# A change to a kernel

A Trainium2 kernel in raw Bass. Each change is traced through the code before it is run; then its result is given, and at the end why.

## The inputs

From the reference program:

~~~python
kernel_name = 'mk_seq_preln_d1_jaxref_r8_cdaf72'
_drawn_inputs = setup_inputs
def setup_inputs(seed: int=0):
    np.random.seed(seed)
    _w = jnp.asarray
    def _L0_attn_setup():
        import jax, jax.numpy as jnp
        import numpy as np
        E = 128
        H = 16
        HD = E // H
        MAX_REL = 20
        key = jax.random.key(seed)
        ks = jax.random.split(key, 12)
        B, S = (4, 128)
        def lin_w(k):
            return jax.random.normal(k, (E, E), dtype=jnp.float32) * (1.0 / np.sqrt(E))
        return {'hidden_states': jax.random.normal(ks[0], (B, S, E), dtype=jnp.float32), 'Wq': lin_w(ks[1]), 'bq': jnp.zeros((E,), jnp.float32), 'Wk': lin_w(ks[2]), 'bk': jnp.zeros((E,), jnp.float32), 'Wv': lin_w(ks[3]), 'bv': jnp.zeros((E,), jnp.float32), 'Wo': lin_w(ks[4]), 'bo': jnp.zeros((E,), jnp.float32), 'rel_k': jax.random.uniform(ks[5], (2 * MAX_REL + 1, HD), jnp.float32, -0.24, 0.24), 'rel_v': jax.random.uniform(ks[6], (2 * MAX_REL + 1, HD), jnp.float32, -0.24, 0.24)}
    _L0_attn_in = _L0_attn_setup()
    def _L0_ffn_setup():
        import jax, jax.numpy as jnp
        import numpy as np
        DIM = 128
        HIDDEN = 384
        SCALE = 1.0 / 127.0
        def _dequant(w_int, dtype):
            return w_int.astype(dtype) * jnp.asarray(SCALE, dtype)
        key = jax.random.key(seed)
        k_x, k_g, k_u, k_d = jax.random.split(key, 4)
        x = jax.random.normal(k_x, (4, 256, DIM), dtype=jnp.float32)
        w_gate = jax.random.randint(k_g, (HIDDEN, DIM), -127, 128, dtype=jnp.int32)
        w_up = jax.random.randint(k_u, (HIDDEN, DIM), -127, 128, dtype=jnp.int32)
        w_down = jax.random.randint(k_d, (DIM, HIDDEN), -127, 128, dtype=jnp.int32)
        return {'x': x, 'w_gate': w_gate, 'w_up': w_up, 'w_down': w_down}
    _L0_ffn_in = _L0_ffn_setup()
    _d = {'L0_attn_hidden_states': _L0_attn_in['hidden_states'], 'L0_attn_Wq': _L0_attn_in['Wq'], 'L0_attn_bq': _L0_attn_in['bq'], 'L0_attn_Wk': _L0_attn_in['Wk'], 'L0_attn_bk': _L0_attn_in['bk'], 'L0_attn_Wv': _L0_attn_in['Wv'], 'L0_attn_bv': _L0_attn_in['bv'], 'L0_attn_Wo': _L0_attn_in['Wo'], 'L0_attn_bo': _L0_attn_in['bo'], 'L0_attn_rel_k': _L0_attn_in['rel_k'], 'L0_attn_rel_v': _L0_attn_in['rel_v'], 'L0_ffn_w_gate': _L0_ffn_in['w_gate'], 'L0_ffn_w_up': _L0_ffn_in['w_up'], 'L0_ffn_w_down': _L0_ffn_in['w_down']}
    _x0 = _d['L0_attn_hidden_states']
    _d['L0_attn_hidden_states'] = jax.random.normal(jax.random.fold_in(jax.random.key(seed), 1), (16, 512, 128), dtype=_x0.dtype)
    del _x0
    return _d
def setup_inputs(seed=0):
    import zlib
    import numpy as np
    out = dict(_drawn_inputs(seed))
    spreads = {'L0_attn_bq': (0.0, 0.53),
     'L0_attn_bk': (0.0, 0.8),
     'L0_attn_bv': (0.0, 0.1),
     'L0_attn_bo': (0.0, 0.1)}
    factors = {'L0_attn_rel_k': 2.784}
    for name, (base, spread) in spreads.items():
        noise = np.random.default_rng([zlib.crc32(name.encode()), seed]).standard_normal(out[name].shape)
        drawn = base * np.exp(spread * noise) if base else spread * noise
        out[name] = jnp.asarray(drawn.astype(out[name].dtype))
    for name, factor in factors.items():
        out[name] = (out[name] * factor).astype(out[name].dtype)
    return out
~~~

## The kernel

This version passes the check below. Parts that the changes do not touch are left out, as marked.

~~~python
from contextlib import ExitStack
import numpy as np
import concourse.bass as bass
from concourse import mybir
F32 = mybir.dt.float32
BF16 = mybir.dt.bfloat16
# ... lines 7 to 13 stand in the diff
H, HD = 16, 8
REL = 20
NREL = 2 * REL + 1
T = S // P
U = B * T
F = 384
FC = F // P
EPS = 1e-5
SLOTS = 6
# ... lines 23 to 25 left out
OPR = SLOTS * HD
# ... lines 27 to 29 left out
HG = 8
NG = H // HG
SUB = T * NG
QB = 2
# ... lines 34 to 37 left out
CW = -(-REL // WB) * WB
V16 = 16
NQ4 = 4
ZLO_0 = P + REL - QB
ZLO_W = ZLO_0 + P
ZHI_0 = -QB
ZHI_W = ZHI_0 + REL + P
EXT_0 = 176
EXT = 2 * EXT_0 + 1
VW = 2 * T * H * V16
VGW = VW + 4 * T * H
# ... lines 49 to 53 left out
class At:
# ... lines 55 to 57 left out
    def plus(self, n):
        return At(self.it, self.c + n, self.per, self.total)
    def count(self, each=1, extra=0):
        return self.it * (self.per * each) + (self.c * each + extra)
    def even(self, n):
        return self.it * (self.per // (2 * n)) + self.c // (2 * n)
    def exists(self):
        return not self.fixed or 0 <= self.it * self.per + self.c < self.total
    def since(self, n):
        return not self.fixed or self.it * self.per + self.c >= n
# ... lines 68 to 75 left out
class Memory:
    def __init__(self, nc, ctx):
        self.nc, self.ctx = nc, ctx
    def sb(self, name, shape, dt=F32):
        return self.ctx.enter_context(self.nc.sbuf_tensor(name, shape, dt))
    def ps(self, name, shape, dt=F32):
        return self.ctx.enter_context(self.nc.psum_tensor(name, shape, dt))
    def sem(self, name):
        return self.ctx.enter_context(self.nc.semaphore(name))
def setup_constants(nc, m, k, d):
    s_ld, s_id, s_z, s_vg, s_v = (m.sem("su_" + n) for n in ("loaded", "pool", "zero", "values", "vector"))
    ones = m.sb("su_ones", [P, P])
    wgi = m.sb("su_wgi", [P, F], I32)
    wui = m.sb("su_wui", [P, F], I32)
    wdi = m.sb("su_wdi", [P, FC, P], I32)
# ... lines 91 to 97 left out
    loads = []
    def toeplitz_k(dst, width, origin):
        for j in range(QB):
            src = bass.AP(d["rkx"].tensor, EXT_0 - origin - j, [[0, SLOTS], [EXT, HD], [1, width]])
            loads.append((dst[QROW * j:QROW * j + OPR, :], src))
    def toeplitz_v(dst, nq, first):
        src = bass.AP(d["rvx"].tensor, (EXT_0 + first) * HD, [[HD, P], [1, nq * HD]])
        loads.append((dst, src))
    toeplitz_k(z[:, 0:ZLO_W], ZLO_W, ZLO_0)
    toeplitz_k(z[:, ZLO_W:], ZHI_W, ZHI_0)
    for j in range(QB):
        loads += [(rkj[QROW * j:QROW * j + OPR, :], d["rkj"]), (slot[QROW * j:QROW * j + OPR, :], d["slot"])]
# ... lines 110 to 112 left out
    for n in ("wq", "wk", "wv", "wo"):
        loads.append((k[n][:, :], d[n]))
    loads += [(wgi[:, :], d["wg"]), (wui[:, :], d["wu"]), (wdi[:, :, :], d["wd"].rearrange("(c p) e -> p c e", p=P)),
              (k["bq"][:, :], d["bq"]), (bkc[:, :], d["bk"]), (rkc[:, :], d["rkh"]),
# ... lines 117 to 119 left out
    with nc.Block() as block:
        @block.sync
        def _(sp):
            sp.wait_ge(s_z, 1)
            for dst, src in loads:
                sp.dma_start(dst, src).then_inc(s_ld, 16)
        @block.gpsimd
        def _(pool):
            n = 0
            def link(ins):
                nonlocal n
                n += 1
                ins.then_inc(s_id, 1)
                pool.wait_ge(s_id, n)
            link(nc.gpsimd.memset(ones[:, :], 1.0))
            link(nc.gpsimd.memset(k["ident"][:, :], 0.0))
            link(nc.gpsimd.affine_select(out=k["ident"][:, :], in_=k["ident"][:, :], compare_op=ALU.not_equal, fill=1.0,
# ... lines 137 to 144 left out
            for p in range(2):
                nc.gpsimd.memset(k["q"][p][:, :, :], 0.0)
                nc.gpsimd.memset(k["qd"][p][:, :, :], 0.0)
                nc.gpsimd.memset(k["vg"][p][:, 0:VW], 0.0).then_inc(s_vg, 1)
        @block.scalar
        def _(act):
            act.wait_ge(s_id, 1)
# ... lines 152 to 157 stand in the diff
            def link(ins):
                nonlocal n
                n += 1
                ins.then_inc(s_v, 1)
                dve.wait_ge(s_v, n)
            for tile in (z, rkj, slot):
# ... lines 164 to 167 left out
            dve.wait_ge(s_ld, 16 * len(loads))
            dve.wait_ge(s_id, 3 + 2 * WR + 1)
            link(nc.vector.tensor_scalar(z[:, 0:ZLO_W], z[:, 0:ZLO_W], rkj[:, 0:1], None, ALU.subtract))
            link(nc.vector.tensor_scalar(z[:, ZLO_W:], z[:, ZLO_W:], rkj[:, 1:2], None, ALU.subtract))
            for part in range(PARTS):
                link(nc.vector.tensor_copy(zp[:, :], z[:, :]))
                if part == 0:
                    link(nc.vector.tensor_scalar(k["z"][:, :], zp[:, :], slot[:, 0:1], None, ALU.mult))
                else:
                    link(nc.vector.scalar_tensor_tensor(out=k["z"][:, :], in0=zp[:, :], scalar=slot[:, part:part + 1],
                                                        in1=k["z"][:, :], op0=ALU.mult, op1=ALU.add))
                if part < PARTS - 1:
                    link(nc.vector.tensor_tensor(z[:, :], z[:, :], zp[:, :], ALU.subtract))
            for name, nq, side in (("tvd", P, 0), ("tvm", CW, 0), ("tvp", CW, 1)):
                v = k[name][:, :].rearrange("p (q d) -> p q d", d=HD)
                link(nc.vector.tensor_tensor(v, v, bc(rvb[:, side, :], 1, nq), ALU.subtract))
            link(nc.vector.tensor_tensor(k["bk0"][:, :], bkc[:, :], rkc[:, 0:1], ALU.add))
            for side in range(2):
                link(nc.vector.tensor_tensor(k["bv2"][:, side, :].rearrange("p (h d) -> p h d", d=HD),
                                             bvb[:, :].rearrange("p (h d) -> p h d", d=HD),
                                             bc(rvb[:, side, :], 1, H), ALU.add))
            link(nc.vector.tensor_reduce(hm[:, :], k["ident"][:, :].rearrange("p (d h) -> p h d", h=H), AX_X, ALU.add))
            link(nc.vector.tensor_scalar(rkd[:, :], rkc[:, :], rkc[:, 0:1], None, ALU.subtract))
            link(nc.vector.tensor_scalar(k["relend"][:, :], hm[:, :], rkd[:, NREL - 1:NREL], None, ALU.mult))
            for i in range(2):
                link(nc.vector.tensor_tensor(k["relbd"][:, i, :].rearrange("p (h r) -> p h r", h=H),
                                             bc(rkd[:, 1 + REL * i:1 + REL * (i + 1)], 1, H),
# ... lines 195 to 203 stand in the diff
            link(nc.vector.memset(k["eps"][:, :], EPS))
            link(nc.vector.memset(k["root"][:, :], -0.5))
            link(nc.vector.memset(k["one"][:, :], 1.0))
def layernorm_statistics(nc, x, tmp, link, s_var):
    for t in range(T):
        ins = nc.vector.bn_stats(tmp["st"][:, t, :], x[:, t, :])
    link(ins)
    nc.vector.memset(tmp["gap"][:, :], 0.0)
    for t in range(T):
        ins = nc.vector.bn_aggr(tmp["mv"][:, t, :], tmp["st"][:, t, :])
    ins.then_inc(s_var, 1)
def inverse_deviation(nc, pool, k, tmp, at, s_var, s_eps, s_rstd):
    pool.wait_ge(s_var, at.count(1, 1))
# ... lines 217 to 225 stand in the diff
    for name, dst, slots_of in (("kop", k["k"][p], K_SLOT), ("qop", k["q"][p], Q_SLOT)):
        for part, slots in slots_of.items():
            src = d[name][bass.ds(batch, 1), part].rearrange("o (d h) t -> (o d) h t", h=H)
            if name == "qop":
                sp.dma_start(dst[slots[0] * HD:(slots[-1] + 1) * HD, :, :], bc(src, 0, len(slots))).then_inc(k["kq_in"][p], 16)
            else:
                for n in slots:
                    sp.dma_start(dst[n * HD:(n + 1) * HD, :, :], src).then_inc(k["kq_in"][p], 16)
def stage_project(nc, m, k, d):
# ... lines 235 to 256 stand in the diff
    with nc.Block() as block:
        @block.sync
        def _(sp):
            def load_x(at):
                sp.dma_start(X[at.c % 2][:, :, :],
                             d["x"][bass.ds(at.count(), 1)].rearrange("o (t p) e -> p (o t) e", p=P)).then_inc(x_in[at.c % 2], 16)
            load_x(at0(0))
            load_x(at0(1))
            def step(at):
                p = at.c % 2
                if at.plus(2).exists():
                    sp.wait_ge(s["xn"], at.count(1, 1))
                    load_x(at.plus(2))
                if not at.plus(1).exists():
                    for b in range(2):
                        sp.wait_ge(out[b], 16 * NOUT * (B // 2 - 1))
                        load_score_operands(sp, k, d, b, b)
                dsts = [d[n][bass.ds(at.count(), 1)].rearrange("o s p t -> p (o s) t") for n in ("qop", "kop")]
                for n, ready in ((0, "qsplit"), (1, "ksplit")):
                    sp.wait_ge(s[ready], at.count(1, 1))
                    sp.dma_start(dsts[n], PB[p][:, n, :, :]).then_inc(out[p], 16)
                sp.wait_ge(s["vdone"], at.count(1, 1))
                sp.dma_start(d["vg"][bass.ds(at.count(), 1)].rearrange("o p t -> p (o t)"), VT[p][:, :]).then_inc(out[p], 16)
            run(sp, step, 2, B)
            for p in range(2):
                sp.wait_ge(out[p], 16 * NOUT * B // 2)
        @block.tensor
        def _(pe):
            def transposes(at):
                pe.wait_ge(s["xn"], at.count(1, 1))
                if at.since(1):
                    pe.wait_ge(s["xTs"], at.count())
                for t in range(T):
                    ins = nc.tensor.transpose(pT[:, t * P:(t + 1) * P], xn[:, t, :], k["ident"][:, :])
                ins.then_inc(s["xT"], 1)
            def project(at, n):
                if n == 0:
                    pe.wait_ge(s["xTs"], at.count(1, 1))
# ... lines 295 to 301 stand in the diff
                    return
                if at.since(1):
                    pe.wait_ge(s["vevac"], at.count())
                for t in range(T):
                    ins = nc.tensor.matmul(pv[:, t * P:(t + 1) * P], xnT[:, t * P:(t + 1) * P], k["wv"][:, :],
                                           start=True, stop=True)
                ins.then_inc(s["proj"], 1)
            def ends(at):
                pe.wait_ge(s["qevac"], at.count(1, 1))
# ... lines 311 to 378 stand in the diff
            def linker(at, done):
                def link(ins):
                    nonlocal done
                    done += 1
                    ins.then_inc(s["dv"], 1)
                    dve.wait_ge(s["dv"], at.count(NLINK, done))
                return link
            def statistics(at):
                p = at.c % 2
                def link(ins):
# ... lines 389 to 411 stand in the diff
                maxima(0)
                maxima(1)
                dve.wait_ge(s["proj"], at.count(3, 3))
                for side in range(2):
                    o = VT[p][:, side * VW // 2:(side + 1) * VW // 2].rearrange("p (t h c) -> p t h c", t=T, h=H)
                    ins = nc.vector.tensor_tensor(o[:, :, :, 0:HD], pv[:, :].rearrange("p (t h d) -> p t h d", t=T, h=H),
                                                  bc(k["bv2"][:, side, :].rearrange("p (h d) -> p h d", h=H), 1, T), ALU.add)
                ins.then_inc(s["vevac"], 1)
                maxima(2)
                dve.wait_ge(s["dsplit"], at.count(1, 1))
# ... lines 422 to 436 stand in the diff
    QD = k["qd"]
    PR = [m.sb(f"b_p{p}", [P, T, H, P]) for p in range(2)]
    WM = m.sb("b_wm", [P, 2, P // (2 * WR * WB), H, WB])
    XT = m.sb("b_xt", [P, NQ4 * P])
    XN = [m.sb(f"b_xn{p}", [P, E]) for p in range(2)]
# ... lines 442 to 447 left out
    SC = [m.ps(f"b_s{p}", [P, 2, S]) for p in range(2)]
    PA = [m.ps(f"b_a{p}", [P, S]) for p in range(2)]
    PV = m.ps("b_pv", [P, NQ4 * P])
    MI = m.ps("b_mi", [P, S])
# ... lines 452 to 459 left out
    SCALE = float(1.0 / np.sqrt(np.float32(HD)))
    PER = 2 * T
    def at0(c):
        return At(0, c, PER, U)
    def window(t, i):
        return abs(t - i) <= 1
    def blocks(t, i, g):
        half = P // QB // 2
        return {0: range(half * g, half * (g + 1)), -1: range(REL // QB), 1: range((P - REL) // QB, P // QB)}.get(t - i, range(0))
    def row_heads(i, c):
        other = (40, 48, 48, 40, 56, 24, 24, 40)
        work = np.cumsum([0] + [(2 if n // NG == i else 1) * H + len(blocks(n // NG, i, n % NG)) + other[n] for n in range(SUB)])
        first, last = (int(round(H * w / work[-1])) for w in work[c:c + 2])
        return range(first, last)
    with nc.Block() as block:
        @block.sync
        def _(sp):
# ... lines 477 to 486 left out
            load_v(at0(0))
            load_v(at0(T))
            guard_rows(at0(0))
            def unit(at):
                if at.c % T == 0 and at.since(T) and at.plus(T).exists():
# ... lines 492 to 495 left out
                if at.since(2):
# ... lines 497 to 499 left out
                if at.plus(1).exists():
# ... lines 501 to 508 left out
        def _(pool):
            def unit(at):
                p, i = (at.c // T) % 2, at.c % T
                one = bc(k["one"][0:OPR, 0:1].to_broadcast([OPR, H]), 2, P // QB)
                if i == 0:
                    pool.wait_ge(kq_in[p], (at.even(T) + 1) * (16 * NKQ))
                if at.since(2):
                    pool.wait_ge(s["s_ready"], at.count(SUB, -SUB))
                for j in range(QB):
                    src = Q[p][0:OPR, :, i * P + j:(i + 1) * P:QB]
                    ins = nc.gpsimd.tensor_tensor(QD[at.c % 2][QROW * j:QROW * j + OPR, :, j:P:QB], src, one, ALU.mult)
# ... lines 520 to 522 left out
        def _(pe):
            def row_scores(at, heads):
                p, i = (at.c // T) % 2, at.c % T
                if at.c % T == 0 and heads[0] == 0:
                    pe.wait_ge(kq_in[p], (at.even(T) + 1) * (16 * NKQ))
                for h in heads:
                    if at.since(1) or h >= 2:
# ... lines 530 to 532 left out
            def scores(at, c):
                t, g, i, p = c // NG, c % NG, at.c % T, (at.c // T) % 2
                out = SC[c % 2]
                if at.since(1) or c >= 2:
# ... lines 537 to 562 left out
            def value_products(at, t):
# ... lines 564 to 567 left out
                if t == 0 and i == 0:
                    pe.wait_ge(v_in[p], (at.even(T) + 1) * 16)
                pe.wait_ge(s["p_ready"], at.count(SUB, NG * (t + 1)))
                for g in range(H // NQ4):
                    for a in range(NQ4):
                        h = NQ4 * a + g
                        nc.tensor.matmul(PV[32 * a:32 * a + V16, g * P:(g + 1) * P], v[:, 0 if t <= i else 1, t, h, :],
                                         PR[at.c % 2][:, t, h, :], start=(t == 0 and g == 0), stop=True,
                                         skip_group_check=True)
# ... lines 577 to 605 left out
                    ins = nc.tensor.transpose(MI[:, g * P:(g + 1) * P], XT[:, g * P:(g + 1) * P], k["ident"][:, :])
# ... lines 607 to 661 left out
        def _(act):
            def exponentials(at, c):
# ... lines 664 to 668 left out
                if t == i:
                    src = SC[c % 2][:, :, :].rearrange("p c (h q) -> p c h q", h=H)
                    out = PR[at.c % 2][:, t, :, 64 * g:64 * g + 64].rearrange("p h (c q) -> p c h q", c=2)
                elif window(t, i):
                    src = SC[c % 2][:, :, :].rearrange("p c (h q) -> p c h q", h=HG)
                    out = out.rearrange("p h (c q) -> p c h q", c=2)
                else:
                    src = SC[c % 2][:, :, :].rearrange("p c (h q) -> p (c h) q", q=P)
                nc.scalar.activation(out, src, ACT.Exp, scale=SCALE).then_inc(s["p_ready"], 1)
# ... lines 678 to 698 left out
        def _(dve):
            nc.vector.memset(PV[:, :], 0.0)
            nc.vector.tensor_copy(idb[:, :], k["ident"][:, :]).then_inc(s["init"], 1)
            def row_max(at, heads):
                for h in heads:
                    dve.wait_ge(s["a_ready"], at.count(H, h + 1))
                    nc.vector.reduce_max(MX[at.c % 2][:, h:h + 1], PA[h % 2][:, :], AX_X).then_inc(s["a_used"], 1)
            def link(at, n, ins):
                ins.then_inc(s["dv"], 1)
                dve.wait_ge(s["dv"], at.count(MCH - 1, n))
            def guard_parts(at):
                p, i = (at.c // T) % 2, at.c % T
                dve.wait_ge(s["a_used"], at.count(H, H))
                if i == 0:
                    dve.wait_ge(v_in[p], (at.even(T) + 1) * 16)
# ... lines 714 to 724 left out
            def keep_values(at, half):
# ... lines 726 to 728 left out
                nc.vector.tensor_tensor(WM[:, half, :, :, :].rearrange("p g h q -> p (g h) q"),
                                        MI[:, :].rearrange("p (n q) -> p n q", q=WB),
                                        bc(k["wmask"][:, :], 1, S // WB), ALU.mult).then_inc(s["w_masked"], 1)
            def normalise(at):
                dve.wait_ge(s["xtt_ready"], at.count(1, 1))
                v = MI[:, :].rearrange("p (n c) -> p n c", c=32)
                nc.vector.reciprocal(RD[:, :], v[:, :, HD]).then_inc(s["rd"], 1)
                dve.wait_ge(s["rd"], at.count(1, 1))
                if at.since(2):
                    dve.wait_ge(xo_out[at.c % 2], at.even(1) * 16)
                xn = XN[at.c % 2][:, :].rearrange("p (a g d) -> p g a d", a=NQ4, d=HD)
                nc.vector.tensor_tensor(xn, MI[:, :].rearrange("p (g a c) -> p g a c", g=NQ4, a=NQ4)[:, :, :, 0:HD],
                                        bc(RD[:, :].rearrange("p (g a) -> p g a", g=NQ4), 3, HD), ALU.mult).then_inc(s["norm"], 1)
# ... lines 742 to 762 left out
def stage_output(nc, m, k, d):
    XA, X, X1 = ([m.sb(f"c_{n}{p}", [P, T, E]) for p in range(2)] for n in ("xa", "x", "x1"))
    XNT = [m.sb(f"c_xnT{p}", [P, S]) for p in range(2)]
    xn, fin, aT = m.sb("c_xn", [P, T, E]), m.sb("c_fin", [P, T, E]), m.sb("c_aT", [P, S])
    sg, hh = m.sb("c_sg", [P, FC, S]), m.sb("c_hh", [P, FC, S])
    tmp = {"st": m.sb("c_st", [P, T, 6]), "mv": m.sb("c_mv", [P, T, 2]), "std": m.sb("c_std", [P, T]),
           "rstd": m.sb("c_rstd", [P, T]), "gap": m.sb("c_gap", [P, 1])}
    pA, pT, py, po = (m.ps(f"c_p{n}", [P, S]) for n in ("a", "t", "y", "o"))
# ... lines 771 to 775 left out
    def at0(c):
        return At(0, c, 2, B)
    with nc.Block() as block:
        @block.sync
        def _(sp):
            def load(at):
                p = at.c % 2
                sp.dma_start(XA[p][:, :, :], d["xo"][bass.ds(at.count(T), T)].rearrange("t p e -> p t e")).then_inc(x_in[p], 16)
                sp.dma_start(X[p][:, :, :], d["x"][bass.ds(at.count(), 1)].rearrange("o (t p) e -> p (o t) e", p=P)).then_inc(x_in[p], 16)
# ... lines 785 to 795 left out
        def _(pool):
            def biased(at):
                x = X[at.c % 2]
                pool.wait_ge(x_in[at.c % 2], at.even(1) * 32 + 32)
                nc.gpsimd.tensor_tensor(x[:, :, :], x[:, :, :], bc(k["bo"][:, :], 1, T), ALU.add).then_inc(s["xb"], 1)
            def deviation(at):
                inverse_deviation(nc, pool, k, tmp, at, s["var"], s["eps"], s["rstd"])
            biased(at0(0))
            deviation(at0(0))
            biased(at0(1))
            def step(at):
                if at.plus(1).exists():
                    deviation(at.plus(1))
                if at.plus(2).exists():
# ... lines 810 to 812 left out
        def _(pe):
            def attention_transposes(at):
                pe.wait_ge(x_in[at.c % 2], at.even(1) * 32 + 32)
                if at.since(1):
                    pe.wait_ge(s["aTs"], at.count())
                for t in range(T):
                    ins = nc.tensor.transpose(pA[:, t * P:(t + 1) * P], XA[at.c % 2][:, t, :], k["ident"][:, :])
                ins.then_inc(s["aT"], 1)
            def output_projection(at):
                pe.wait_ge(s["aTs"], at.count(1, 1))
                if at.since(1):
# ... lines 824 to 827 left out
            def row_transposes(at):
                pe.wait_ge(s["xn"], at.count(1, 1))
                if at.since(1):
                    pe.wait_ge(s["xTs"], at.count())
                for t in range(T):
                    ins = nc.tensor.transpose(pT[:, t * P:(t + 1) * P], xn[:, t, :], k["ident"][:, :])
                ins.then_inc(s["xT"], 1)
            def gate_and_up(at, c):
                n = (at.c * FC + c) % 2
                if c == 0:
                    pe.wait_ge(s["xTs"], at.count(1, 1))
                if c >= 2 or at.since(1):
                    pe.wait_ge(s["hid"], at.count(FC, c - 1))
                nc.tensor.matmul(PG[n][:, :], k["wg"][:, c * P:(c + 1) * P], XNT[at.c % 2][:, :], start=True, stop=True).then_inc(s["gate"], 1)
                nc.tensor.matmul(PU[n][:, :], k["wu"][:, c * P:(c + 1) * P], XNT[at.c % 2][:, :], start=True, stop=True).then_inc(s["up"], 1)
            def down(at, c):
                pe.wait_ge(s["hid"], at.count(FC, c + 1))
                if c == 0 and at.since(1):
                    pe.wait_ge(s["fin"], at.count())
                for t in range(T):
                    ins = nc.tensor.matmul(po[:, t * P:(t + 1) * P], hh[:, c, t * P:(t + 1) * P], k["wd"][:, c, :],
                                           start=c == 0 and t == 0, stop=c == FC - 1, skip_group_check=True)
                if c == FC - 1:
                    ins.then_inc(s["down"], 1)
            attention_transposes(at0(0))
            output_projection(at0(0))
            attention_transposes(at0(1))
            row_transposes(at0(0))
            def step(at):
                after = at.plus(1)
                gate_and_up(at, 0)
                if after.exists():
                    output_projection(after)
# ... lines 861 to 864 left out
                if after.exists():
                    row_transposes(after)
                if at.plus(2).exists():
# ... lines 868 to 870 left out
        def _(act):
            def transposed_attention(at):
                act.wait_ge(s["aT"], at.count(1, 1))
                if at.since(1):
                    act.wait_ge(s["y"], at.count())
                nc.scalar.copy(aT[:, :], pA[:, :]).then_inc(s["aTs"], 1)
            def transposed_rows(at):
                act.wait_ge(s["xT"], at.count(1, 1))
                nc.scalar.copy(XNT[at.c % 2][:, :], pT[:, :]).then_inc(s["xTs"], 1)
            transposed_attention(at0(0))
            transposed_attention(at0(1))
            transposed_rows(at0(0))
            def step(at):
                for c in range(FC):
                    act.wait_ge(s["gate"], at.count(FC, c + 1))
                    if at.since(1):
                        act.wait_ge(s["hid"], at.count(FC, c - FC + 1))
                    nc.scalar.activation(sg[:, c, :], PG[(at.c * FC + c) % 2][:, :], ACT.Silu).then_inc(s["silu"], 1)
                if at.plus(1).exists():
                    transposed_rows(at.plus(1))
                if at.plus(2).exists():
# ... lines 892 to 894 left out
        def _(dve):
            def residual(at):
                p = at.c % 2
                if at.since(2):
# ... lines 899 to 901 left out
                nc.vector.tensor_tensor(X1[p][:, :, :], py[:, :].rearrange("p (t e) -> p t e", t=T), X[p][:, :, :], ALU.add).then_inc(s["x1"], 1)
                dve.wait_ge(s["x1"], at.count(1, 1))
                def link(ins):
                    ins.then_inc(s["dv"], 1)
                    dve.wait_ge(s["dv"], at.count(1, 1))
                layernorm_statistics(nc, X1[p], tmp, link, s["var"])
            def normalise(at):
# ... lines 909 to 915 stand in the diff
                if at.since(1):
                    dve.wait_ge(s["down"], at.count())
                nc.vector.tensor_tensor(hh[:, c, :], sg[:, c, :], PU[(at.c * FC + c) % 2][:, :], ALU.mult).then_inc(s["hid"], 1)
            residual(at0(0))
            normalise(at0(0))
            def step(at):
                after = at.plus(1)
                hidden(at, 0)
                if after.exists():
                    residual(after)
                hidden(at, 1)
                if after.exists():
                    normalise(after)
                hidden(at, 2)
                dve.wait_ge(s["down"], at.count(1, 1))
                if at.since(1):
                    dve.wait_ge(s["out"], at.count(16))
                nc.vector.tensor_tensor(fin[:, :, :], po[:, :].rearrange("p (t e) -> p t e", t=T), X1[at.c % 2][:, :, :], ALU.add).then_inc(s["fin"], 1)
            run(dve, step, 2, B)
def program(nc, d):
    for name, shape, dt in (("qop", (B, PARTS, P, S), BF16), ("kop", (B, PARTS, P, S), BF16),
# ... lines 937 to 939 left out
    with ExitStack() as keep:
        m = Memory(nc, keep)
        k = {"ident": m.sb("ident", [P, P]), "wmask": m.sb("wmask", [P, WB]),
             "red": m.sb("red", [P, WR, V16]), "z": m.sb("z", [P, ZLO_W + ZHI_W], BF16),
             "tvd": m.sb("tvd", [P, P * HD]), "tvm": m.sb("tvm", [P, CW * HD]), "tvp": m.sb("tvp", [P, CW * HD]),
             "wq": m.sb("wq", [P, P]), "wk": m.sb("wk", [P, P]), "wv": m.sb("wv", [P, P]), "wo": m.sb("wo", [P, P]),
# ... lines 946 to 951 stand in the diff
             "qd": [m.sb(f"qd{p}", [P, H, P], BF16) for p in range(2)],
             "vg": [m.sb(f"vg{p}", [P, VGW]) for p in range(2)]}
        for stage in (setup_constants, stage_project, stage_attend, stage_output):
            with ExitStack() as ctx:
                stage(nc, Memory(nc, ctx), k, d)
def kernel(**inputs):
    import concourse.bacc as _bacc
    from concourse.bass_utils import run_bass_kernel_spmd as _run
    a = {n.removeprefix("L0_"): np.asarray(v) for n, v in inputs.items()}
# ... lines 961 to 963 left out
    clipped = np.clip(np.arange(-EXT_0, EXT_0 + 1), -REL, REL) + REL
    arrays = {
        "x": a["attn_hidden_states"],
        "wq": by_d(a["attn_Wq"]).T, "wk": by_d(a["attn_Wk"]).T, "wv": a["attn_Wv"].T, "wo": a["attn_Wo"].T,
        "bq": by_d(a["attn_bq"])[:, None], "bk": by_d(a["attn_bk"])[:, None],
        "bv": a["attn_bv"][None, :], "bo": a["attn_bo"][None, :],
        "rkh": np.repeat(rel_k.T, H, axis=0),
        "rkj": np.tile(rel_k[[0, NREL - 1]].T, (SLOTS, 1)),
        "slot": np.repeat([[n in K_SLOT[part] for part in range(PARTS)] for n in range(SLOTS)], HD, axis=0).astype(np.float32),
        "rkx": rel_k[clipped].T, "rvx": rel_v[clipped], "rv": rel_v,
        "wg": a["ffn_w_gate"].T, "wu": a["ffn_w_up"].T, "wd": a["ffn_w_down"].T,
    }
    arrays = {"in_" + n: np.ascontiguousarray(v) for n, v in arrays.items()}
    nc = _bacc.Bacc("TRN2", target_bir_lowering=False, num_devices=1)
    d = {n[3:]: nc.dram_tensor(n, v.shape, mybir.dt.from_np(v.dtype), kind="ExternalInput").ap() for n, v in arrays.items()}
    d["out"] = nc.dram_tensor("out", (B, S, E), F32, kind="ExternalOutput").ap()
# ... lines 980 to 982 left out
~~~

## The check

Each version is built for the chip and then run in the instruction-level simulator with its race detector on. The run must end, and the outputs must be finite and agree with the reference within bounds. A version can fail by a data race, a semaphore race, a deadlock, NaN or inf, wrong values, a read of memory that it has not written, or a refusal by the build. The simulator fills memory that was never written with NaN and refuses most reads of bytes that still belong to an earlier tile.

## Change 1, to the kernel above

~~~diff
--- before.py
+++ after.py
@@ -7,7 +7,7 @@
 I32 = mybir.dt.int32
 ALU = mybir.AluOpType
 ACT = mybir.ActivationFunctionType
-AX_X = mybir.AxisListType.X
+AX_X, AX_XY = mybir.AxisListType.X, mybir.AxisListType.XY
 ONES_BF16 = float(np.array([0x3F803F80], np.uint32).view(np.float32)[0])
 P = 128
 B, S, E = 16, 512, 128
@@ -152,6 +152,9 @@
             for lo, hi, value in ((0, GROW, 0.0), (GROW, P, 1.0)):
                 nc.scalar.activation(k["k"][1][lo:hi, :, :].rearrange("p h t -> p (h t)"),
                                      ones[lo:hi, 0:1].to_broadcast([hi - lo, H * S]), ACT.Copy, scale=value)
+            act.wait_ge(s_ld, 16 * len(loads))
+            for dst, src in ((k["wg"][:, :], wgi[:, :]), (k["wu"][:, :], wui[:, :]), (k["wd"][:, :, :], wdi[:, :, :])):
+                nc.scalar.activation(dst, src, ACT.Copy, scale=float(np.float32(1.0 / 127.0)))
         @block.vector
         def _(dve):
             n = 0
@@ -195,9 +198,7 @@
                                              bc(hm[:, :], 2, REL), ALU.mult))
             link(nc.vector.tensor_reduce(k["red"][:, :, 0:HD],
                                          k["ident"][:, :].rearrange("p (b j d) -> p b d j", b=WR, d=HD), AX_X, ALU.add))
-            for dst, src in ((k["wg"][:, :], wgi[:, :]), (k["wu"][:, :], wui[:, :]), (k["wd"][:, :, :], wdi[:, :, :])):
-                link(nc.vector.tensor_copy(dst, src))
-                link(nc.vector.tensor_scalar(dst, dst, float(np.float32(1.0 / 127.0)), None, ALU.mult))
+            link(nc.vector.tensor_scalar(k["minus"][:, :], k["ident"][:, :], -1.0, None, ALU.mult))
             dve.wait_ge(s_vg, 2)
             for p in range(2):
                 nc.vector.memset(k["vg"][p][:, 0:VW].rearrange("p (n c) -> p n c", c=V16)[:, :, HD:HD + 1], 1.0)
@@ -217,9 +218,9 @@
     nc.gpsimd.tensor_tensor(tmp["std"][:, :], tmp["mv"][:, :, 1], k["eps"][:, 0:1].to_broadcast([P, T]), ALU.add).then_inc(s_eps, 1)
     pool.wait_ge(s_eps, at.count(1, 1))
     nc.gpsimd.tensor_tensor(tmp["rstd"][:, :], tmp["std"][:, :], k["root"][:, 0:1].to_broadcast([P, T]), ALU.pow).then_inc(s_rstd, 1)
-def layernorm_rows(nc, x, xn, tmp):
+def layernorm_rows(engine, x, xn, tmp):
     for t in range(T):
-        ins = nc.vector.tensor_scalar(xn[:, t, :], x[:, t, :], tmp["mv"][:, t, 0:1], tmp["rstd"][:, t:t + 1],
+        ins = engine.tensor_scalar(xn[:, t, :], x[:, t, :], tmp["mv"][:, t, 0:1], tmp["rstd"][:, t:t + 1],
                                       ALU.subtract, ALU.mult)
     return ins
 def load_score_operands(sp, k, d, batch, p):
@@ -235,22 +236,22 @@
     X = [m.sb(f"a_x{p}", [P, T, E]) for p in range(2)]
     xn = m.sb("a_xn", [P, T, E])
     xnT = m.sb("a_xnT", [P, S])
-    QF = [m.sb(f"a_qf{p}", [P, 2, S]) for p in range(2)]
+    QF = [m.sb(f"a_qf{p}", [P, S]) for p in range(2)]
     PB = [m.sb(f"a_parts{p}", [P, 2, PARTS, S], BF16) for p in range(2)]
     VT = k["vg"]
-    qr, kr = m.sb("a_qr", [P, S]), m.sb("a_kr", [P, S])
+    qr = m.sb("a_qr", [P, S])
     db, dr = m.sb("a_db", [P, 3, T * H], BF16), m.sb("a_dr", [P, T * H])
-    gr = m.sb("a_gr", [P, 2, T, H])
+    gr, idle = m.sb("a_gr", [P, T, H]), m.sb("a_idle", [P, 1])
     tmp = {"st": m.sb("a_st", [P, T, 6]), "mv": m.sb("a_mv", [P, T, 2]), "std": m.sb("a_std", [P, T]),
            "rstd": m.sb("a_rstd", [P, T]), "gap": m.sb("a_gap", [P, 1])}
     pT, pq, pk, pv = (m.ps(f"a_p{n}", [P, S]) for n in "tqkv")
     pd = m.ps("a_pd", [P, T * H])
-    pr = [m.ps(f"a_pr{n}", [P, S]) for n in range(2)]
-    names = ("x_in0", "x_in1", "var", "eps", "rstd", "xn", "xT", "xTs", "proj", "qevac", "kevac", "qsplit", "ksplit", "vevac",
+    pr = m.ps("a_pr", [P, 2, S])
+    names = ("x_in0", "x_in1", "var", "eps", "rstd", "xn", "xT", "xTs", "proj", "qevac", "kevac", "kless", "kpart", "qsplit", "ksplit", "vevac",
              "ends", "dsplit", "rel", "relmax", "vdone", "out0", "out1", "dv", "stats", "pl")
     s = {n: m.sem("a_s_" + n) for n in names}
     x_in, out = ([s[f"{n}{p}"] for p in range(2)] for n in ("x_in", "out"))
-    NLINK = 3 + 1
+    NLINK = 3
     NOUT = 2 + 1
     def at0(c):
         return At(0, c, 2, B)
@@ -295,7 +296,7 @@
                     if at.since(1):
                         pe.wait_ge(s["qevac"], at.count())
                 if n == 1 and at.since(1):
-                    pe.wait_ge(s["kevac"], at.count())
+                    pe.wait_ge(s["ksplit"], at.count())
                 if n < 2:
                     nc.tensor.matmul((pq, pk)[n][:, :], k[("wq", "wk")[n]][:, :], xnT[:, :],
                                      start=True, stop=True).then_inc(s["proj"], 1)
@@ -311,68 +312,93 @@
                 if at.since(1):
                     pe.wait_ge(s["dsplit"], at.count())
                 for t in range(T):
-                    ins = nc.tensor.matmul(pd[:, t * H:(t + 1) * H], QF[at.c % 2][:, 0, t * P:(t + 1) * P],
+                    ins = nc.tensor.matmul(pd[:, t * H:(t + 1) * H], QF[at.c % 2][:, t * P:(t + 1) * P],
                                            k["relend"][:, :], start=True, stop=True)
                 ins.then_inc(s["ends"], 1)
             def relative_terms(at, t):
+                if t or at.since(1):
+                    pe.wait_ge(s["relmax"], at.count(T, t))
                 for i in range(2):
-                    if t or at.since(1):
-                        pe.wait_ge(s["relmax"], at.count(2 * T, 2 * t + i - 1))
-                    nc.tensor.matmul(pr[i][:, 0:H * REL], PB[at.c % 2][:, 0, 0, t * P:(t + 1) * P],
-                                     k["relbd"][:, i, :], start=True, stop=True).then_inc(s["rel"], 1)
+                    ins = nc.tensor.matmul(pr[:, i, 0:H * REL], PB[at.c % 2][:, 0, 0, t * P:(t + 1) * P],
+                                           k["relbd"][:, i, :], start=True, stop=True)
+                ins.then_inc(s["rel"], 1)
+            def subtract_k_part(at, part):
+                pe.wait_ge(s[("kevac", "kpart")[part]], at.count(1, 1))
+                nc.tensor.matmul(pk[:, :], k["minus"][:, :], PB[at.c % 2][:, 1, part, :],
+                                 start=False, stop=True, skip_group_check=True).then_inc(s["kless"], 1)
             transposes(at0(0))
             for n in range(3):
                 project(at0(0), n)
+            subtract_k_part(at0(0), 0)
             def step(at):
                 after = at.plus(1)
                 ends(at)
                 relative_terms(at, 0)
                 if after.exists():
                     transposes(after)
+                subtract_k_part(at, 1)
                 for t in range(1, T):
                     relative_terms(at, t)
                     if after.exists():
                         project(after, t - 1)
+                if after.exists():
+                    subtract_k_part(after, 0)
             run(pe, step, 2, B)
         @block.scalar
         def _(act):
             def rows(at):
-                p = at.c % 2
                 act.wait_ge(s["xT"], at.count(1, 1))
                 if at.since(1):
                     act.wait_ge(s["proj"], at.count(3))
                 nc.scalar.copy(xnT[:, :], pT[:, :]).then_inc(s["xTs"], 1)
+            def part(at, n, part, bank):
+                bias = k[("bq", "bk0")[n]][:, 0:1]
+                return nc.scalar.activation(PB[at.c % 2][:, n, part, :], bank[:, :], ACT.Identity, bias=bias)
+            def projected(at):
                 act.wait_ge(s["proj"], at.count(3, 1))
                 if at.since(2):
-                    act.wait_ge(out[p], at.even(1) * (16 * NOUT))
-                nc.scalar.activation(PB[p][:, 0, 0, :], pq[:, :], ACT.Identity, bias=k["bq"][:, 0:1])
-                nc.scalar.activation(QF[p][:, 0, :], pq[:, :], ACT.Identity, bias=k["bq"][:, 0:1]).then_inc(s["qevac"], 1)
+                    act.wait_ge(out[at.c % 2], at.even(1) * (16 * NOUT))
+                part(at, 0, 0, pq)
+                nc.scalar.activation(QF[at.c % 2][:, :], pq[:, :], ACT.Identity, bias=k["bq"][:, 0:1]).then_inc(s["qevac"], 1)
                 act.wait_ge(s["proj"], at.count(3, 2))
-                nc.scalar.activation(PB[p][:, 1, 0, :], pk[:, :], ACT.Identity, bias=k["bk0"][:, 0:1])
-                nc.scalar.activation(QF[p][:, 1, :], pk[:, :], ACT.Identity, bias=k["bk0"][:, 0:1]).then_inc(s["kevac"], 1)
+                part(at, 1, 0, pk).then_inc(s["kevac"], 1)
+                act.wait_ge(s["kless"], at.count(2, 1))
+                part(at, 1, 1, pk).then_inc(s["kpart"], 1)
             rows(at0(0))
+            projected(at0(0))
             def step(at):
                 if at.plus(1).exists():
                     rows(at.plus(1))
+                act.wait_ge(s["kless"], at.count(2, 2))
+                part(at, 1, 2, pk).then_inc(s["ksplit"], 1)
+                if at.plus(1).exists():
+                    projected(at.plus(1))
             run(act, step, 2, B)
         @block.gpsimd
         def _(pool):
             def deviation(at):
                 inverse_deviation(nc, pool, k, tmp, at, s["var"], s["eps"], s["rstd"])
-            deviation(at0(0))
-            deviation(at0(1))
+            def normalise(at):
+                pool.wait_ge(s["rstd"], at.count(1, 1))
+                if at.since(1):
+                    pool.wait_ge(s["xT"], at.count())
+                nc.gpsimd.tensor_tensor(idle[:, :], k["eps"][:, :], k["eps"][:, :], ALU.add)
+                layernorm_rows(nc.gpsimd, X[at.c % 2], xn, tmp).then_inc(s["xn"], 1)
+            for b in range(2):
+                deviation(at0(b))
+                normalise(at0(b))
             def step(at):
                 p = at.c % 2
-                for n, rest, evac, split in ((0, qr, "qevac", "qsplit"), (1, kr, "kevac", "ksplit")):
-                    pool.wait_ge(s[evac], at.count(1, 1))
-                    if at.since(1):
-                        pool.wait_ge(s[split], at.count())
-                    nc.gpsimd.tensor_tensor(rest[:, :], QF[p][:, n, :], PB[p][:, n, 0, :], ALU.subtract)
-                    nc.gpsimd.tensor_tensor(PB[p][:, n, 1, :], QF[p][:, n, :], PB[p][:, n, 0, :], ALU.subtract).then_inc(s["pl"], 1)
-                    pool.wait_ge(s["pl"], at.count(2, 1 + n))
-                    nc.gpsimd.tensor_tensor(PB[p][:, n, 2, :], rest[:, :], PB[p][:, n, 1, :], ALU.subtract).then_inc(s[split], 1)
+                pool.wait_ge(s["qevac"], at.count(1, 1))
+                if at.since(1):
+                    pool.wait_ge(s["qsplit"], at.count())
+                nc.gpsimd.tensor_tensor(qr[:, :], QF[p][:, :], PB[p][:, 0, 0, :], ALU.subtract)
+                nc.gpsimd.tensor_tensor(PB[p][:, 0, 1, :], QF[p][:, :], PB[p][:, 0, 0, :], ALU.subtract).then_inc(s["pl"], 1)
+                pool.wait_ge(s["pl"], at.count(1, 1))
+                nc.gpsimd.tensor_tensor(PB[p][:, 0, 2, :], qr[:, :], PB[p][:, 0, 1, :], ALU.subtract).then_inc(s["qsplit"], 1)
                 if at.plus(2).exists():
                     deviation(at.plus(2))
+                    normalise(at.plus(2))
             run(pool, step, 2, B)
         @block.vector
         def _(dve):
@@ -389,23 +415,18 @@
                     ins.then_inc(s["stats"], 1)
                     dve.wait_ge(s["stats"], at.count(1, 1))
                 dve.wait_ge(x_in[p], at.even(1) * 16 + 16)
+                if at.since(1):
+                    dve.wait_ge(s["xn"], at.count())
                 layernorm_statistics(nc, X[p], tmp, link, s["var"])
-            def normalise(at):
-                dve.wait_ge(s["rstd"], at.count(1, 1))
-                if at.since(1):
-                    dve.wait_ge(s["xT"], at.count())
-                layernorm_rows(nc, X[at.c % 2], xn, tmp).then_inc(s["xn"], 1)
             for b in range(2):
                 statistics(at0(b))
-                normalise(at0(b))
             def step(at):
                 p = at.c % 2
                 link = linker(at, 0)
                 def maxima(t):
-                    for i in range(2):
-                        dve.wait_ge(s["rel"], at.count(2 * T, 2 * t + i + 1))
-                        nc.vector.reduce_max(gr[:, i, t, :], pr[i][:, 0:H * REL].rearrange("p (h r) -> p h r", h=H),
-                                             AX_X).then_inc(s["relmax"], 1)
+                    dve.wait_ge(s["rel"], at.count(T, t + 1))
+                    nc.vector.tensor_reduce(gr[:, t, :], pr[:, :, 0:H * REL].rearrange("p c (h r) -> p h c r", h=H), AX_XY,
+                                            ALU.max).then_inc(s["relmax"], 1)
                 dve.wait_ge(s["ends"], at.count(1, 1))
                 link(nc.vector.tensor_copy(db[:, 0, :], pd[:, :]))
                 nc.vector.tensor_tensor(dr[:, :], pd[:, :], db[:, 0, :], ALU.subtract).then_inc(s["dsplit"], 1)
@@ -422,15 +443,12 @@
                 link(nc.vector.tensor_copy(db[:, 1, :], dr[:, :]))
                 link(nc.vector.tensor_tensor(db[:, 2, :], dr[:, :], db[:, 1, :], ALU.subtract))
                 nc.vector.tensor_copy(VT[p][:, VW + T * H:VGW], db[:, :, :].rearrange("p c n -> p (c n)"))
+                maxima(3)
+                dve.wait_ge(s["relmax"], at.count(T, T))
+                nc.vector.tensor_scalar(VT[p][:, VW:VW + T * H].rearrange("p (t h) -> p t h", t=T), gr[:, :, :], 0.0, None,
+                                        ALU.max).then_inc(s["vdone"], 1)
                 if at.plus(2).exists():
                     statistics(at.plus(2))
-                maxima(3)
-                dve.wait_ge(s["relmax"], at.count(2 * T, 2 * T))
-                link(nc.vector.tensor_tensor(gr[:, 0, :, :], gr[:, 0, :, :], gr[:, 1, :, :], ALU.max))
-                nc.vector.tensor_scalar(VT[p][:, VW:VW + T * H].rearrange("p (t h) -> p t h", t=T), gr[:, 0, :, :], 0.0, None,
-                                        ALU.max).then_inc(s["vdone"], 1)
-                if at.plus(2).exists():
-                    normalise(at.plus(2))
             run(dve, step, 2, B)
 def stage_attend(nc, m, k, d):
     K, Q, VG = k["k"], k["q"], k["vg"]
@@ -909,7 +927,7 @@
                 dve.wait_ge(s["rstd"], at.count(1, 1))
                 if at.since(1):
                     dve.wait_ge(s["xT"], at.count())
-                layernorm_rows(nc, X1[at.c % 2], xn, tmp).then_inc(s["xn"], 1)
+                layernorm_rows(nc.vector, X1[at.c % 2], xn, tmp).then_inc(s["xn"], 1)
             def hidden(at, c):
                 dve.wait_ge(s["silu"], at.count(FC, c + 1))
                 dve.wait_ge(s["up"], at.count(FC, c + 1))
@@ -946,6 +964,7 @@
              "bq": m.sb("bq", [P, 1]), "bk0": m.sb("bk0", [P, 1]), "relend": m.sb("relend", [P, H]),
              "bv2": m.sb("bv2", [P, 2, P]), "bo": m.sb("bo", [P, P]), "relbd": m.sb("relbd", [P, 2, H * REL], BF16),
              "wg": m.sb("wg", [P, F]), "wu": m.sb("wu", [P, F]), "wd": m.sb("wd", [P, FC, P]), "eps": m.sb("eps", [P, 1]), "root": m.sb("root", [P, 1]), "one": m.sb("one", [P, 1]),
+             "minus": m.sb("minus", [P, P], BF16),
              "kq_in": [m.sem(f"kq_in{p}") for p in range(2)],
              "k": [m.sb(f"k{p}", [P, H, S], BF16) for p in range(2)],
              "q": [m.sb(f"q{p}", [P, H, S], BF16) for p in range(2)],
~~~

### Trace

1. Hunks in order.
 - `AX_XY` is added.
 - Setup ACT waits for all loads, then writes `wg/wu/wd` from int32. DVE drops those links and writes `k["minus"]`.
 - `layernorm_rows` takes an engine.
 - Stage a: `QF` and `qr` shrink, `kr` goes, `gr` becomes `[P,T,H]`, `idle` is new, `pr` becomes one `[P,2,S]` PSUM tensor. Semaphores `kless` and `kpart` are new; NLINK goes from 4 to 3.
 - PE: k projection waits `ksplit`, one `relmax` and one `rel` per t, new `subtract_k_part` into `pk`.
 - ACT: `projected` plus three k parts. Pool: `normalise` moves here and the k split goes.
 - DVE: one reduce per t, `statistics` waits `xn`.
 - Stage c passes `nc.vector`; `minus` is allocated in bf16.

2. Setup. `act.wait_ge(s_ld, 16 * len(loads))` is the full total of one semaphore, so every `wgi/wui/wdi` byte has landed. ScalarE computes in fp32, so int32 in and a scale of 1/127 gives the old product. These writes carry no increment, as with the `k["k"][1]` writes beside them; their readers are in a later Block. `minus` reads `ident` after DVE's `s_id` wait; its values 0 and -1 are exact in bf16. It is written before stage a reads it.

3. Space. SBUF in stage a loses two `[P,S]` halves of `QF` and `kr`, and gains 4 bytes of `idle` and 256 bytes of `minus`. PSUM: `pT,pq,pk,pv` use four banks, `pd` one, `pr` 4 KiB in two, so seven as before. A matmul writes `pr[:, i, 0:320]`, 1280 bytes, inside one bank.

4. Does `start=False` into `pk` add or overwrite? The k projection has `start=True` over all 512 columns and 128 partitions, so by the Trainium skill's PSUM page every bit of that bank is set. Between it and the two subtractions PE writes `pv`, `pd`, `pr` and `pT` with start, all other banks, so no clear reaches `pk`. Both subtractions accumulate.

5. Values. Part 0 is bf16(pk + b). The matmul gives -part0 exactly, so `pk` holds pk - part0; adding b gives the residual, and part 1 is its bf16. Again for part 2. Rounding of the PSUM add is near 2^-24 of a bias of order one, comparable with the old rounding of pk + b. Operands `minus` and `PB` are both bf16.

6. Bank use of `pk`, batch 0. PE subtract 0 waits `kevac` >= 1, set on ACT's part 0 read. ACT waits `kless` >= 1, reads part 1, sets `kpart` = 1. PE waits `kpart` >= 1 and sets `kless` = 2. ACT waits 2, reads part 2, sets `ksplit` = 1. `project(1,1)` waits `ksplit` >= 1. Batch 5: `kless` values 11 and 12, `kevac` and `kpart` 6. Batch 15: 31 and 32, 16. Each access to the bank is ordered.

7. Can this chain deadlock? PE prologue ends in subtract(0,0), served by ACT's prologue `projected(0)`. PE step 0: ends (`qevac` 1), terms 0, transposes(1) needs `xn` >= 2 and `xTs` >= 1. Pool's `normalise(1)` needs `xT` >= 1 and `var` >= 2; DVE's `statistics(1)` needs `xn` >= 1 from `normalise(0)`. None waits on PE step 0. ACT step 0: `rows(1)` needs `xT` 2 and `proj` 3, both issued before subtract(0,1). Then `kless` 2 arrives. `projected(1)` needs `proj` 4, from project(1,0), which needs `xTs` 2 and `qevac` 1. The closing subtract(1,0) needs `kevac` 2, reached after project(1,1). No cycle in the first trip.

8. Middle trip, at = 5. ACT `projected(6)` waits `out[0]` >= 3*48 = 144, the DMAs of batches 0, 2 and 4, which need `qsplit`, `ksplit` and `vdone` of 4 only. DVE `statistics(7)` waits `xn` >= 7, from Pool step 4's `normalise(6)`, which needs `xT` >= 6 and `var` 7 from DVE step 4. SP's `load_x(7)` waits `xn` >= 6. Last trip: the after branches vanish and subtract(15,1) still meets `kpart` 16. It advances.

9. Does `PB` get overwritten early? Parts of slot p are written after ACT's `out[p]` wait, or by Pool after `qevac`, which follows that wait. PE reads of the old slot precede `project(after,0)` on PE, whose matmuls complete in order, so `proj` covers them. DVE's `VT` write has no own `out` wait, yet follows `ends`, which follows `qevac`, which follows ACT's wait covering all three DMAs. Ordered.

10. LayerNorm on Pool. `mv` is written by DVE and Pool waited `s_var`; `rstd` is Pool's own, with `s["rstd"]` waited at at+1. The GPSIMD page warns that consecutive Pool instructions are no barrier across cores, but these rows stay on their own partitions and carry the wait. DVE's next `bn_aggr` over `mv` waits `xn` >= at. The last of four row instructions increments `xn`; each core works in order, so its completion covers the earlier three. `xn` overwrite waits `xT`. `idle` reads initialised `eps` and is never read. `tensor_scalar` with two fp32 `[P,1]` scalars in SBUF touches no PSUM.

11. Pool q split: `pl` rises once per batch and is waited at at+1; `qr` reuse waits `qsplit` at at. Matches.

12. Maxima. PE waits `relmax` >= 4*at+t before writing both banks; `rel` rises once, on the second matmul. DVE waits 4*at+t+1 and reduces view p h c r over c and r to `[P,16]`, the same maximum as before. Reading two PSUM banks in one instruction is allowed by the skill's advanced details page. `gr` is complete when `relmax` reaches 4*at+4, which is waited. Links: db 0, db 1, db 2 are three, equal to NLINK.

13. Loop form: `projected(at.plus(1))` uses `since(2)` on the shifted index, just as `rows(at.plus(1))` did, and `even` of c = 2 gives it+1. Consistent.

14. Nothing stands against the version. The riskiest access is the accumulating matmul on `pk` between ACT reads, closed by `kevac`/`kpart` on PE and `kless` on ACT. The expectation is a clean run; the residue of doubt is the builder's view of Pool `tensor_scalar` and the XY reduce.

Verdict before the run: it passes the check (chance of passing: 87 in 100).

### Result

The version passed the check.

## Why change 1 passed

A near version failed with a data race:

~~~text
RaceCondition: Single-core race (core 0)
WRITE(a_gap) without proper synchronization with prior op WRITE(a_gap) which is Pool instruction #23, but this WRITE is only synchronized with Pool instructions through #22.
Prior Instruction I-684 :  PL TensorTensor wait:S[a_s_rstd]>=1 out=[dt.float32@a_gap_set:[[1, 128], [1, 1]]] in=[dt.float32@eps_set:[[1, 128], [1, 1]], dt.float32@eps_set:[[1, 128], [1, 1]]] op=AluOpType.add 
Current Instruction I-816 : DVE Memset wait:S[a_s_stats]>=2 out=[dt.float32@a_gap_set:[[1, 128], [1, 1]]] mode=Const constant=0 
~~~

From that version to this one:

~~~diff
--- before.py
+++ after.py
@@ -242,5 +242,5 @@
     qr = m.sb("a_qr", [P, S])
     db, dr = m.sb("a_db", [P, 3, T * H], BF16), m.sb("a_dr", [P, T * H])
-    gr = m.sb("a_gr", [P, T, H])
+    gr, idle = m.sb("a_gr", [P, T, H]), m.sb("a_idle", [P, 1])
     tmp = {"st": m.sb("a_st", [P, T, 6]), "mv": m.sb("a_mv", [P, T, 2]), "std": m.sb("a_std", [P, T]),
            "rstd": m.sb("a_rstd", [P, T]), "gap": m.sb("a_gap", [P, 1])}
@@ -383,5 +383,5 @@
                 if at.since(1):
                     pool.wait_ge(s["xT"], at.count())
-                nc.gpsimd.tensor_tensor(tmp["gap"][:, :], k["eps"][:, :], k["eps"][:, :], ALU.add)
+                nc.gpsimd.tensor_tensor(idle[:, :], k["eps"][:, :], k["eps"][:, :], ALU.add)
                 layernorm_rows(nc.gpsimd, X[at.c % 2], xn, tmp).then_inc(s["xn"], 1)
             for b in range(2):
@@ -416,8 +416,8 @@
                     dve.wait_ge(s["stats"], at.count(1, 1))
                 dve.wait_ge(x_in[p], at.even(1) * 16 + 16)
+                if at.since(1):
+                    dve.wait_ge(s["xn"], at.count())
                 layernorm_statistics(nc, X[p], tmp, link, s["var"])
             for b in range(2):
-                if b:
-                    dve.wait_ge(s["rstd"], b)
                 statistics(at0(b))
             def step(at):
~~~

The place most easily broken is LayerNorm scratch memory now that `normalise` runs on Pool. `layernorm_statistics` still does `nc.vector.memset(tmp["gap"][:, :], 0.0)` and `bn_aggr` into `tmp["mv"]` on DVE.

In the near version Pool's spacer wrote `tmp["gap"]`. Of Pool's semaphores, DVE's second `statistics` had waited only on `rstd` >= 1. That orders it after Pool instruction #22, by the code likely the `pow` that increments `s_rstd`. The spacer is #23, so DVE's memset I-816 is unordered with I-684, as the message says.

The passing version removes the shared bytes with `idle`, which only Pool writes. It also adds `dve.wait_ge(s["xn"], at.count())`: for batch 1 that is `xn` >= 1, set by the last of four row instructions, which comes after the spacer. The same wait keeps `bn_aggr` from overwriting `mv` while Pool still reads `tmp["mv"][:, t, 0:1]`. The `rstd` wait did not cover those reads in the prologue. Either edit alone was not run.

The rule is from the message: a write needs a wait that covers the other engine's last access to those bytes. A wait on an earlier Pool instruction is not enough. The `pk` chain is separately closed by `kevac`, `kless`, `kpart` and `ksplit`.

On a chip. No chip run of this version is shown, and a pass in the simulator leaves that open.

The trace in hindsight. The forecast was right. Step 10 decided the LayerNorm part: it found that `bn_aggr` over `mv` now waits `xn`, and that `idle` is never read. It did not mention DVE's memset of `gap`, the bytes in the near version's race. Steps 4 and 6 closed the `pk` bank soundly.

Step 1 is false in "`QF` and `qr` shrink": `qr` stays `[P, S]`; only `QF` shrinks, while `kr` is dropped. Step 3 left the smaller `gr` out of its sum, which does not change the result. The counts in steps 6, 8, 11 and 12 recompute as written.

The result settles, for the build and simulator, the doubt over Pool `tensor_scalar` and the XY reduce.

To carry over. When work moves from DVE to Pool, list every scratch tile both engines touch, spacer writes included, and check that the wait before reuse counts the other engine's last access, not an earlier instruction's semaphore such as `rstd`.
